# A change to a kernel

A Trainium2 kernel in raw Bass. Each change is traced through the code before it is run; then its result is given, and at the end why.

## The inputs

The reference program's inputs, by name, type and shape:

~~~text
x: float32 [3125, 256]
src: int32 [50000]
dst: int32 [50000]
edge_weight: float32 [50000]
L0_gnn_fc_w: float32 [3, 256, 256]
L0_gnn_fc_b: float32 [3, 256]
L0_gnn_ch_w: float32 [3, 4, 64, 64]
L0_gnn_ch_b: float32 [3, 4, 64]
L0_gnn_mlp_w: float32 [256, 768]
L0_gnn_mlp_b: float32 [256]
L1_gnn_theta_w: float32 [256, 256]
L1_gnn_theta_b: float32 [256]
L1_gnn_phi_w: float32 [256, 256]
L1_gnn_phi_b: float32 [256]
L2_gnn_W: float32 [256, 256]
L2_gnn_a_left: float32 [8, 32]
L2_gnn_a_right: float32 [8, 32]
L3_gnn_thetas: float32 [3, 256, 256]
L3_gnn_phis: float32 [3, 256, 256]
L3_gnn_gammas: float32 [3, 256]
L3_gnn_betas: float32 [3, 256]
~~~

## The kernel

This version passes the check below. Parts that the changes do not touch are left out, as marked.

~~~python
import concourse.bass as bass
from concourse import mybir
from contextlib import ExitStack, contextmanager
F32 = mybir.dt.float32
BF16 = mybir.dt.bfloat16
F16 = mybir.dt.float16
I32 = mybir.dt.int32
ALU = mybir.AluOpType
ACT = mybir.ActivationFunctionType
AX = mybir.AxisListType
ds = bass.ds
P = 128
N = 3125
E = 50000
D = 256
NT = (N + P - 1) // P
NP = NT * P
LAST = N - (NT - 1) * P
GT = 4
NG = -(-E // (P * GT))
SETS = 6
DEEP = 2 * SETS
ET = NG * GT
EP = ET * P
CHAIN = ET
# ... lines 26 to 31 left out
OB = 4
BT = 2 * GT
NB = ET // BT
LO = 32
HI = -(-(N + 1) // LO)
LAYERS = 3
NODE_UNROLL = 5
# ... lines 39 to 42 left out
        self.eng, self.sem, self.n, self.turn, self.per, self.at = eng, sem, 0, 0, 0, 0
# ... lines 44 to 62 left out
def pipelined(total, unroll, eng, *steps, flat=False, head=0):
    most = max(lead for _, lead in steps)
    turns = 0 if flat else (total - head - max(most, 3)) // unroll
    def straight(s):
        for fn, lead in steps:
            if 0 <= s + lead < total:
                fn(s + lead, (s + lead) % unroll, (s + lead) // unroll)
    for s in range(-most, head):
        straight(s)
    if turns:
        with eng.Fori(0, turns) as i:
            for j in range(unroll):
                for fn, lead in steps:
                    fn(i * unroll + (head + j + lead), (j + lead) % unroll, i + (head + j + lead) // unroll)
    for s in range(head + turns * unroll, total):
        straight(s)
class Gathered:
    def __init__(self, sem):
        self.sem, self.before = sem, 0
    def arrived(self, eng, dmas):
        eng.wait_ge(self.sem, dmas * 16 + self.before)
    def close(self, dmas):
        self.before += 16 * dmas
class Stage:
# ... lines 87 to 89 left out
    def sem(self, name):
        self.sems.append(self.stack.enter_context(self.nc.semaphore(f"{self.name}_{name}")))
        return self.sems[-1]
# ... lines 93 to 96 left out
        before, Stage.used = Stage.used, sorted(s.num for s in self.sems)
# ... lines 98 to 107 left out
    def __exit__(self, *a):
        return self.stack.__exit__(*a)
def build(nc, a, out):
    top = ExitStack()
# ... lines 112 to 117 stand in the diff
            return nc.dram_tensor(name, shape, dt).ap()
        def carve(base, *wanted):
            at, made = 0, []
            for shape, dt in wanted:
# ... lines 122 to 125 left out
                v = base[:, at:at + words]
# ... lines 127 to 138 left out
        AGW = AGW_BASE.rearrange("p (t d) -> p t d", d=RW)
        AGG = AGW[:, :, 0:D]
# ... lines 141 to 145 left out
        GBASE, OBASE = WORK[:, 0:SETS * GT * TW], WORK[:, SETS * GT * TW:SETS * GT * TW + OB * GT * RW]
        G, = carve(GBASE, ((SETS * GT, TW), F32))
        O, = carve(OBASE, ((OB, GT, D), F32))
# ... lines 149 to 170 left out
        before = sb("before", [P, P])
# ... lines 172 to 176 left out
        TURNED = sb("TURNED", [P, (3 * LAYERS + 3) * 2 * D])
        MW, TH1, DF1, W2, TH3, DF3 = carve(TURNED, ((LAYERS, 2, D), F32), *[((2, D), F32)] * 3, *[((LAYERS, 2, D), F32)] * 2)
# ... lines 179 to 188 left out
        first_dst, first_src = sb("first_dst", [P, NT], I32), sb("first_src", [P, NT], I32)
# ... lines 190 to 192 left out
        T = dram("table", [NP, D])
        T2 = dram("table_attention", [NP, TW])
        PR = dram("edge_results", [EP + 2, D])
        PA = dram("edge_results_attention", [EP + 1, RW])
        ERT = dram("er_table", [NP, HEADS])
        ERE = dram("er_edges", [EP, HEADS])
        flag_src = dram("flag_src", [EP, 1])
        PRC, PAC = (rows[0:EP, :].rearrange("(p c) d -> p c d", c=CHAIN) for rows in (PR, PA))
        count_src, start_src = sb("count_src", [HI, LO]), sb("start_src", [HI, LO])
# ... lines 202 to 207 stand in the diff
        def one_hot_pairs(eng, dst, key, t, n, width, iota2):
            shape = [P, n // 2, width, 2]
            return eng.tensor_tensor(dst, key[:, ds(t, n)].rearrange("p (a b) -> p a b", b=2).unsqueeze(2).broadcast_to(shape),
                                     iota2[:, 0:width, :].unsqueeze(1).broadcast_to(shape), ALU.is_equal)
        def spread_counts(c, numbers, dst):
            return c.eng.tensor_tensor(dst, rows_of[:, :].unsqueeze(2).broadcast_to([HI, 4, LO]),
                                       numbers[:, :].unsqueeze(1).broadcast_to([HI, 4, LO]), ALU.mult)
        def setup():
# ... lines 216 to 230 left out
            with Stage(nc, "set") as st:
# ... lines 232 to 234 left out
                (zeroed, filled, prev_in, padded, blank, src_in, dst_in, w_in, gcn_in, x_in, rest_in, cast_dst,
                 hot_sem, made, held, summed, wide, gw_made, gw_moved, chain,
                 spread_sem, picked, rooted, masks, xturned, xt, product, scaled, done, stored, row_stored) = (st.sem(n) for n in names)
# ... lines 238 to 508 left out
        def numbers_and_weights_beside(st, name):
# ... lines 510 to 556 left out
            def on_vector(eng):
# ... lines 558 to 573 left out
                def chains(n, w, i):
                    done = n * (steps + 1)
# ... lines 576 to 653 left out
            def on_tensor(eng):
                def extras(g, q, turn):
# ... lines 656 to 670 left out
                    if chain_step(g) is not None:
                        n, w, i = chain_step(g)
                        done = n * (steps + 1)
# ... lines 674 to 708 left out
        def rank_beside(layer):
            first = (layer - 1) * RANKS
            steps = RANKS
            def beside(st, name):
# ... lines 713 to 718 left out
                def at(phase, fn):
# ... lines 720 to 839 left out
        def node_products(name, stage, w1, out1, w2=None, out2=None, gather=None, table=None, table2=None, scatter=None, marks=None,
                          norm=None, crossing=None, keep_turned=False):
            n2 = 0 if w2 is None else w2.shape[2]
            u = NODE_UNROLL
            with Stage(nc, name) as st:
                names = ("staged", "turned", "xt", "made", "moved", "done", "chain", "passed", "stored", "selected", "crossed", "mended",
                         "ends_turned", "carried")
                staged, turned, xt, made, moved, done, chain, passed, stored, selected, crossed, mended, ends_turned, carried = (st.sem(n) for n in names)
                got = gathered[0:NT // u]
# ... lines 849 to 853 left out
                mps = st.stack.enter_context(nc.psum_tensor(f"{name}_m", [P, 4, 512], F32))
# ... lines 855 to 857 left out
                if gather is not None or scatter is not None or marks is not None:
                    @block.gpsimd
                    def _(eng):
                        if gather is not None:
                            rows, index = gather
# ... lines 863 to 866 left out
                        if marks is not None:
                            mark(eng, *marks, scatter_sem)
                        if scatter is not None:
                            source, rows, index = scatter
                            for t in range(NT):
                                eng.wait_ge(done, u + t + 1)
                                eng.indirect_dma_start(rows, bass.IndirectOffsetOnAxis(ap=index[:, t:t + 1], axis=0),
                                                       source[:, t, :], None, bounds_check=EP - 1, oob_is_err=False).then_inc(scatter_sem.sem, 16)
                        if marks is not None or scatter is not None:
                            scatter_sem.arrived(eng, NT)
                @block.vector
                def _(eng):
                    eng.sem_inc(done, u)
                    def select(t, slot, _):
                        eng.wait_ge(crossed, t + 1)
                        eng.tensor_scalar(SEL[:, slot, :], iota_b[:, :], KJ[:, crossing, ds(t, 1)], None, ALU.is_equal).then_inc(selected, 1)
                    if crossing is not None:
                        if norm is None:
                            eng.sem_inc(mended, u)
                        if crossing:
                            eng.wait_ge(ends_turned, 1)
                            run_over_chains(eng, crossing - 1, mps[:, 0, 0:D]).then_inc(carried, 1)
                    def add_up(t, slot, turn):
                        first = 0
                        if gather is not None:
                            got[slot].arrived(eng, turn + 1)
                            eng.wait_ge(crossed, t + (u + 1))
                            mend_max(eng, t, xps[:, t % 2, 0:D], crossing - 1).then_inc(added, 1)
# ... lines 895 to 899 left out
                        if norm:
                            eng.wait_ge(added, t * adds + (adds - 1))
                            eng.sem_inc(apart, 1)
                        eng.bn_stats(BS[:, slot, :], tile_of(X, t)).then_inc(added, 1)
                    def aggregate(t, slot, _):
                        eng.wait_ge(added, t * adds + adds)
                        eng.sem_inc(apart, 1)
# ... lines 907 to 909 left out
                    def apply(t, slot, _):
# ... lines 911 to 917 left out
                    def ahead(t, slot, turn):
                        if gather is not None:
                            got[slot].arrived(eng, turn + 1)
                            eng.wait_ge(crossed, t + (u + 1))
                            eng.tensor_tensor(tile_of(AGG, t), xps[:, t % 2, 0:D], tile_of(AGG, t), ALU.add).then_inc(mended, 1)
                            eng.wait_ge(mended, t + (u + 1))
                        eng.wait_ge(turned, t + 1)
                        stage(eng, t, slot, chain, staged)
                    def behind(t, slot, _):
# ... lines 927 to 937 stand in the diff
                    if crossing is not None:
                        eng.sem_inc(crossed, u)
                        if crossing:
                            turn_ends(eng, mps[:, 0, 0:D]).then_inc(ends_turned, 1)
                            eng.wait_ge(carried, 1)
                            turn_ends_back(eng, mps[:, 1, 0:D]).then_inc(ends_turned, 1)
                            eng.wait_ge(carried, 2)
                    def cross(t, slot, _):
                        eng.wait_ge(selected, t + 1)
                        if norm is None:
# ... lines 948 to 950 left out
                        eng.matmul(xps[:, t % 2, 0:D], SEL[:, slot, :], CARRY if crossing else ENDS, start=True, stop=True).then_inc(crossed, 1)
# ... lines 952 to 958 left out
                    def product(t, slot, _):
                        eng.wait_ge(xt, t + (u + 1))
                        eng.wait_ge(done, t + 2)
                        here = C[:, t, 0:D] if keep_turned else XT[:, slot, :]
                        for k in range(2):
                            last = eng.matmul(mps[:, t % 4, 0:D], here[:, k * P:(k + 1) * P], w1[:, k, :],
                                              start=k == 0, stop=k == 1)
                        if n2:
                            for k in range(2):
# ... lines 968 to 974 stand in the diff
                    eng.sem_inc(xt, u)
                    if crossing:
                        eng.wait_ge(ends_turned, 2)
                        eng.activation(CARRY, mps[:, 1, 0:D], ACT.Copy).then_inc(carried, 1)
                    def ahead(t, slot, _):
                        eng.wait_ge(turned, t + (u + 1))
                        eng.wait_ge(made_free, t + 1)
                        eng.activation(C[:, t, 0:D] if keep_turned else XT[:, slot, :], tps[:, t % 2, 0:D], ACT.Copy).then_inc(xt, 1)
                    def behind(t, slot, _):
# ... lines 984 to 990 stand in the diff
                        eng.activation(root[:, slot:slot + 1], root[:, slot:slot + 1], ACT.Sqrt).then_inc(rooted, 1)
                    def keep(t, slot, _):
                        eng.wait_ge(factors, t * 2 + 2)
                        eng.activation(tile_of(X, t), tile_of(X, t), ACT.Identity,
                                       bias=shift[:, slot:slot + 1], scale=factor[:, slot:slot + 1]).then_inc(staged, 1)
# ... lines 996 to 1012 stand in the diff
            if scatter is not None or marks is not None:
                scatter_sem.close(NT)
        def tile_of(view, t):
            return view[:, ds(t, 1), :].rearrange("p o d -> p (o d)") if not isinstance(t, int) else view[:, t, :]
        def stage_gcn(layer):
            def stage(eng, t, slot, chain, staged):
                eng.scalar_tensor_tensor(TMP2[:, slot, :], tile_of(AGG, t), norm_in[:, ds(t, 1)], CHB[:, layer, :],
# ... lines 1020 to 1023 left out
        def gcn_table(layer):
            def out1(eng, t, slot, ps):
                return eng.activation(TMP[:, slot, :], ps, ACT.Copy, scale=norm_out[:, ds(t, 1)])
            def out2(eng, t, slot, ps, done):
                eng.tensor_tensor(tile_of(X, t), ps[:, D:2 * D], tile_of(X, t), ALU.add)
                eng.scalar_tensor_tensor(tile_of(AGG, t), GB[:, layer, :], norm_out[:, ds(t, 1)], TMP[:, slot, :],
                                         ALU.mult, ALU.add).then_inc(done, 1)
            return out1, out2
        def nothing_beside(st, name):
            return {}
        def edge_pass(name, index, ops, mask, weighted, beside=nothing_beside, picks=()):
            op0, op1 = ops
            sets = SETS if weighted or picks else DEEP
            U = 2 * sets
            more, = carve(AGW_BASE, ((SETS * GT, D), F32))
            def slot(g, k):
# ... lines 1040 to 1049 stand in the diff
                moved, linked = (st.sem(n) for n in ("moved", "linked"))
                if weighted:
                    mv = st.stack.enter_context(nc.psum_tensor(f"{name}_mv", [P, 4, 2 * D], F32))
                if picks:
                    keyed, laid, spread, hots, used = (st.sem(n) for n in ("keyed", "laid", "spread", "hots", "used"))
                    rows_ps = st.stack.enter_context(nc.psum_tensor(f"{name}_pr", [P, 2, 512], F32))
                    made_ps = st.stack.enter_context(nc.psum_tensor(f"{name}_pm", [P, 4, 512], F32))
                side = beside(st, name)
                flat = side.get("flat", True)
                def beside_on(engine, eng):
                    return side[engine](eng) if engine in side else ([], [])
                block = st.block()
# ... lines 1062 to 1075 stand in the diff
                        q = g % sets
                        if g >= sets and weighted:
                            eng.wait_ge(moved, 2 * (g - sets + 1))
                        elif g >= sets:
# ... lines 1080 to 1087 stand in the diff
                        if i < len(picks):
                            eng.wait_ge(laid, i + 1)
                            if i >= 2:
                                eng.wait_ge(hots, (i - 1) * BITS)
                            eng.matmul(rows_ps[:, i % 2, 0:P], ones[:, :], diag[:, i % 2, :], start=True, stop=True).then_inc(spread, 1)
                    def pick(g, q, turn):
                        if g not in pick_of:
                            return
                        i = pick_of[g]
# ... lines 1097 to 1099 left out
                        if i >= 4:
                            eng.wait_ge(linked, (picks[i - 4] + 1) * GT + 8)
                        for c in range(BITS):
                            eng.wait_ge(hots, i * BITS + c + 1)
                            for j in range(c * CH, (c + 1) * CH):
                                n = P if j < NT - 1 else LAST
                                last = eng.matmul(made_ps[:, i % 4, 0:D], hot_rows[0:n, i % 2, j, :], AGG[0:n, j, :], start=j == 0, stop=j == NT - 1)
# ... lines 1107 to 1109 left out
                    if steps:
                        pipelined(NG, U, eng, *steps, flat=flat)
                    if "tensor_end" in side:
                        side["tensor_end"](eng)
# ... lines 1114 to 1124 stand in the diff
                    early, late = beside_on("scalar", eng)
                    steps = [*early, *([(move, 0)] if weighted else []), *late]
                    if steps:
                        pipelined(NG, U, eng, *steps, flat=flat)
                @block.vector
                def _(eng):
                    eng.sem_inc(linked, 8)
                    def link(g, q, turn):
                        for k in range(GT):
# ... lines 1134 to 1140 stand in the diff
                                    eng.wait_ge(used, (pick_of[g] + 1) * BITS)
                                    here = made_ps[:, pick_of[g] % 4, 0:D]
                            else:
                                if k % 2 == 0:
                                    eng.wait_ge(moved, g * 2 + (k // 2 + 1))
                                here = mv[:, 2 * (q % 2) + k // 2, k % 2 * D:(k % 2 + 1) * D]
                            if k == 0 and isinstance(g, int) and g == 0:
                                eng.tensor_copy(O[:, 0, 0, :], here).then_inc(linked, 1)
                                continue
                            eng.wait_ge(linked, g * GT + (k + 8))
                            behind = O[:, q % OB, k - 1, :] if k else O[:, (q - 1) % OB, GT - 1, :]
                            eng.scalar_tensor_tensor(O[:, q % OB, k, :], behind, mask[:, ds(g * GT + k, 1)], here, op0, op1).then_inc(linked, 1)
                    def lay_out(g, q, turn):
                        if g in pick_of:
                            i = pick_of[g]
# ... lines 1156 to 1158 left out
                    def one_hots(g, q, turn):
                        if g in pick_of:
                            i = pick_of[g]
                            eng.wait_ge(spread, i + 1)
                            for c in range(BITS):
                                if i >= 2:
                                    eng.wait_ge(used, (i - 2) * BITS + c + 1)
                                at = slice(c * CH, (c + 1) * CH)
                                eng.tensor_tensor(hot_rows[:, i % 2, at, :], rows_ps[:, i % 2, 0:P].unsqueeze(1).broadcast_to([P, CH, P]),
                                                  key[:, at].unsqueeze(2).broadcast_to([P, CH, P]), ALU.is_equal).then_inc(hots, 1)
                    if picks:
                        eng.tensor_copy(node_of[:, :], index.rearrange("p (g k) -> p g k", k=GT)[:, :, GT - 1]).then_inc(keyed, 1)
                        eng.tensor_scalar(key[:, :], iota_b[:, 0:NT], float(P), iota_p[:, 0:1], ALU.mult, ALU.add).then_inc(keyed, 1)
                        eng.wait_ge(keyed, 2)
                    picking = [(lay_out, 7), (one_hots, 5)] if picks else []
                    early, late = beside_on("vector", eng)
                    pipelined(NG, U, eng, *early, *picking, (link, 0), *late, flat=flat, head=0 if flat else U)
                    if "vector_end" in side:
# ... lines 1177 to 1182 stand in the diff
            u = NODE_UNROLL
            SELS, CARRY, HALVES = carve(GBASE, ((u, P), F32), ((D,), F32), ((2, P), F32))
            with Stage(nc, name) as st:
                names = ("chain", "selected", "crossed", "mended", "ends_turned", "carried", "turned", "evicted", "rooted", "normed",
                         "made", "moved", "stored", "spread", "rooted_rows", "scaled_rows", "done")
                (chain, selected, crossed, mended, ends_turned, carried, turned, evicted, rooted, normed,
                 made, moved, stored, spread, rooted_rows, scaled_rows, done) = (st.sem(n) for n in names)
                got = gathered[0:NT // u]
                ps = st.stack.enter_context(nc.psum_tensor(f"{name}_ps", [P, 4, 512], F32))
# ... lines 1192 to 1194 left out
                def _(eng):
                    rows, index = gather
                    for t in range(NT):
                        got[t % u].arrived(eng, t // u)
                        eng.indirect_dma_start(AGG[:, t, :], None, rows,
                                               bass.IndirectOffsetOnAxis(ap=index[:, t:t + 1], axis=0)).then_inc(got[t % u].sem, 16)
                @block.tensor
                def _(eng):
                    turn_ends(eng, ps[:, 0, 0:D]).then_inc(ends_turned, 1)
                    eng.wait_ge(carried, 1)
                    turn_ends_back(eng, ps[:, 1, 0:D]).then_inc(ends_turned, 1)
                    eng.wait_ge(carried, 2)
                    def cross(t):
# ... lines 1208 to 1210 left out
                        eng.matmul(ps[:, 2 + t % 2, 0:D], SELS[:, t % u, :], CARRY, start=True, stop=True).then_inc(crossed, 1)
                    def turn(t):
# ... lines 1213 to 1216 left out
                        for k in range(2):
                            at = slice(k * P, (k + 1) * P)
# ... lines 1219 to 1226 left out
                    for t in range(NT):
                        if t % u == 0:
                            eng.wait_ge(normed, (t // u + 1) * 2)
                        if t >= 4:
                            eng.wait_ge(moved, t - 3)
# ... lines 1232 to 1238 left out
                def _(eng):
# ... lines 1240 to 1251 left out
                    if w1 is None:
                        for c in range(NT // u):
                            at = slice(c * u, (c + 1) * u)
# ... lines 1255 to 1260 left out
                def _(eng):
                    c = Count(eng, chain)
                    def select(t):
# ... lines 1264 to 1271 left out
                    run_over_chains(eng, 1, ps[:, 0, 0:D]).then_inc(carried, 1)
                    for t in range(u):
                        select(t)
                    for t in range(NT):
                        got[t % u].arrived(eng, t // u + 1)
                        eng.wait_ge(crossed, t + 1)
                        mend_max(eng, t, ps[:, 2 + t % 2, 0:D], 1).then_inc(mended, 1)
# ... lines 1279 to 1289 left out
                    eng.sem_inc(rooted, 1)
# ... lines 1291 to 1295 left out
                    eng.sem_inc(rooted, 1)
                    if w1 is not None:
                        for t in range(NT):
                            eng.wait_ge(made, t + 1)
                            eng.tensor_copy(AGG[:, t, :], ps[:, t % 4, 0:D]).then_inc(moved, 1)
                        return
                    def rows_of(k):
                        for t in range(k * u, (k + 1) * u):
                            eng.wait_ge(made, t + 1)
                            eng.tensor_tensor(X[:, t, :], ps[:, t % 4, 0:D], X[:, t, :], ALU.add).then_inc(moved, 1)
                        eng.wait_ge(moved, (k + 1) * u)
# ... lines 1307 to 1312 left out
                        at = slice(k * u, (k + 1) * u)
                        c.link(eng.tensor_scalar(RST[:, at], MV[:, at, 1], EPS, None, ALU.add))
                        eng.sem_inc(spread, 1)
                    def factors_of(k):
                        at = slice(k * u, (k + 1) * u)
                        eng.wait_ge(rooted_rows, k + 1)
                        c.link(eng.reciprocal(RST[:, at], RST[:, at]))
                        c.link(eng.scalar_tensor_tensor(NMR[:, at], MV[:, at, 0], -1.0, RST[:, at], ALU.mult, ALU.mult))
                        eng.sem_inc(scaled_rows, 1)
# ... lines 1322 to 1324 left out
                            factors_of(k - 1)
                    factors_of(NT // u - 1)
                @block.sync
# ... lines 1328 to 1347 stand in the diff
                def steps_on(engine):
                    def steps(eng):
                        lists = [side[engine](eng) for side in sides if engine in side]
# ... lines 1351 to 1355 left out
        def own_term_beside(w, bias=None):
            def beside(st, name):
                made, moved = st.sem("own_made"), st.sem("own_moved")
                own = st.stack.enter_context(nc.psum_tensor(f"{name}_own", [P, 2, 512], F32))
                def on_tensor(eng):
                    def multiply(g, q, turn):
                        if g < NT:
                            if g >= 2:
                                eng.wait_ge(moved, g - 1)
# ... lines 1365 to 1370 left out
                def on_scalar(eng):
                    def move(g, q, turn):
                        if g < NT:
                            eng.wait_ge(made, g + 1)
                            eng.activation(C[:, g, 0:D], own[:, g % 2, 0:D], ACT.Copy).then_inc(moved, 1)
# ... lines 1376 to 1378 left out
        def copy_to(dst):
            def out1(eng, t, slot, ps):
                return eng.activation(tile_of(dst, t), ps, ACT.Copy)
            return out1
        def flow_l0():
            for l in range(LAYERS):
                edge_pass(f"e{l}", SRCI, (ALU.mult, ALU.add), NST, True, rank_beside(l) if l else numbers_and_weights_beside)
                if l < LAYERS - 1:
                    out1, out2 = gcn_table(l + 1)
                    node_products(f"n{l + 1}", stage_gcn(l), GW[:, l + 1], out1, MW[:, l], out2,
                                  gather=(PR, end_sum), table=(AGG, T), crossing=0)
                else:
                    def out1(eng, t, slot, ps):
                        return eng.activation(TMP[:, slot, :], ps, ACT.Copy)
                    def out2(eng, t, slot, ps, done):
                        eng.tensor_tensor(tile_of(X, t), TMP[:, slot, :], tile_of(X, t), ALU.add).then_inc(done, 1)
                    node_products("n3", stage_gcn(l), MW[:, l], out1, None, out2, gather=(PR, end_sum), crossing=0)
# ... lines 1396 to 1402 stand in the diff
            W1, W2_ = BT + 1, BT + 2
            raw = YBASE[:, 0:ET * HEADS]
            HW = HEADS * W2_
            ER, WL, WM, EM, run, zed, lrelu, score, prob, DEN, low_by, same_by, scaled_row, first_i, er_first = carve(
                AGW_BASE, ((ET + 2, HEADS), F32), ((NB, W2_), F32), ((NB, W2_), F32), ((2, 2, HW), F32), ((HW,), F32),
# ... lines 1408 to 1411 left out
            U = SETS
            with Stage(nc, "att") as st:
                got = gathered[0:SETS]
                stored = [st.sem(f"stored{b}") for b in range(OB)]
                names = ("raw_in", "first", "er_in", "flags_in", "masks", "packed", "chain", "scored", "expd", "dens", "rowed", "weighed", "linked",
                         "dens_in", "rescaled", "made")
                (raw_in, first, er_in, flags_in, masks, packed, chain, scored, expd, dens, rowed, weighed, linked,
                 dens_in, rescaled, made) = (st.sem(n) for n in names)
# ... lines 1420 to 1423 left out
                def _(eng):
                    eng.dma_start(raw, ERE.rearrange("(p c) h -> p (c h)", p=P)).then_inc(raw_in, 16)
                    eng.wait_ge(masks, 1)
                    eng.dma_start(LOWE[:, :], flag_src.rearrange("(p c) o -> p (c o)", p=P)).then_inc(flags_in, 16)
                    def store(b, q, turn):
                        eng.wait_ge(rowed, b + 1)
                        for h in range(2):
                            eng.wait_ge(linked, b * BT + (h + 1) * GT)
                            eng.dma_start(PAC[:, ds(b * BT + h * GT, GT), :], OA[:, q % 2, h * GT:(h + 1) * GT, :]).then_inc(stored[q % 2 * 2 + h], 16)
                    pipelined(NB, U, eng, (store, 0), flat=True)
                    for k in range(OB):
                        eng.wait_ge(stored[k], 16 * -(-(NG - k) // OB))
                @block.gpsimd
                def _(eng):
                    eng.wait_ge(first, 1)
                    eng.indirect_dma_start(er_first, None, ERT, bass.IndirectOffsetOnAxis(ap=first_i, axis=0)).then_inc(er_in, 16)
                    for g in range(NG):
# ... lines 1441 to 1443 left out
                        for k in range(GT):
                            t = g * GT + k
                            eng.indirect_dma_start(G[:, q * GT + k, :], None, T2,
                                                   bass.IndirectOffsetOnAxis(ap=SRCI[:, t:t + 1], axis=0)).then_inc(got[q].sem, 16)
# ... lines 1448 to 1479 left out
                def _(eng):
# ... lines 1481 to 1501 left out
                    def soft(b, q, turn):
                        i = q % 2
                        if not (isinstance(b, int) and b == 0):
                            eng.tensor_copy(heads(EM[:, i, 0])[:, :, 0:1], heads(EM[:, 1 - i, 1])[:, :, BT:W1]).then_inc(chain, 1)
                            eng.wait_ge(chain, b * 5)
                        eng.wait_ge(packed, b + 1)
                        eng.tensor_tensor_scan(run, low_by[:, i, 0:HW], EM[:, i, 0], LOW, ALU.add, ALU.max).then_inc(chain, 1)
                        if not isinstance(b, int) or b >= 2:
                            eng.wait_ge(rowed, b - 1)
                        eng.wait_ge(chain, b * 5 + 1)
                        rev = slice(None, None, -1)
                        eng.tensor_tensor_scan(EM[:, i, 1, rev], low_by[:, i, 1:HW + 1][:, rev], run[:, rev],
                                               LOW, ALU.add, ALU.max).then_inc(chain, 1)
                        eng.wait_ge(chain, b * 5 + 2)
                        er = ER[:, ds(b * BT, W2_), :].rearrange("p t h -> p h t").unsqueeze(1).broadcast_to([P, 2, HEADS, W2_])
                        eng.tensor_tensor(zed.rearrange("p k (h t) -> p k h t", h=HEADS), EM[:, i].rearrange("p k (h t) -> p k h t", h=HEADS),
                                          er, ALU.add).then_inc(chain, 1)
                        eng.wait_ge(chain, b * 5 + 3)
                        eng.scalar_tensor_tensor(lrelu, zed, 0.2, zed, ALU.mult, ALU.max).then_inc(chain, 1)
                        eng.wait_ge(chain, b * 5 + 4)
                        if not isinstance(b, int) or b >= 2:
                            eng.wait_ge(expd, b * 2 - 2)
                        eng.tensor_tensor(score[:, i], lrelu[:, 0], lrelu[:, 1], ALU.subtract).then_inc(scored, 1)
                    def gather_up(b, q, turn):
                        i = q % 2
                        at_start = isinstance(b, int) and b == 0
                        eng.wait_ge(expd, b * 2 + 2)
                        p = heads(pp[:, i, 0:HW])
                        eng.tensor_tensor(heads(prob[:, i])[:, :, 0:1], heads(prob[:, i])[:, :, 0:1], heads(DEN[:, 1 - i])[:, :, BT:W1], ALU.mult).then_inc(dens_in, 1)
                        if not at_start:
                            eng.wait_ge(linked, b * BT)
                            eng.tensor_tensor(scaled_row.rearrange("p (h c) -> p h c", h=HEADS),
                                              OA[:, 1 - i, BT - 1, 0:D].rearrange("p (h c) -> p h c", h=HEADS),
                                              p[:, :, 0:1].broadcast_to([P, HEADS, D // HEADS]), ALU.mult).then_inc(rescaled, 1)
                        eng.wait_ge(dens_in, b + 1)
                        if not isinstance(b, int) or b >= 2:
                            eng.wait_ge(rowed, b - 1)
                        eng.tensor_tensor_scan(DEN[:, i], same_by[:, i], prob[:, i], 0.0, ALU.mult, ALU.add).then_inc(dens, 1)
                        for h in range(2):
                            if h == 0 and not at_start:
                                eng.wait_ge(linked, b * BT)
                            for k in range(2):
                                s = (2 * q + h) % SETS * GT + 2 * k
                                rows = G[:, s:s + 2, 0:D].rearrange("p t (h c) -> p t h c", h=HEADS)
                                w = p[:, :, 1 + h * GT + 2 * k:1 + h * GT + 2 * k + 2].rearrange("p h t -> p t h")
                                last = eng.tensor_tensor(gp[:, 2 * h + k].rearrange("p t (h c) -> p t h c", h=HEADS), rows,
                                                         w.unsqueeze(3).broadcast_to([P, 2, HEADS, D // HEADS]), ALU.mult)
                                last.then_inc(made, 1)
                            eng.wait_ge(made, b * 4 + (h + 1) * 2)
                            eng.sem_inc(weighed, 1)
                            if not isinstance(b, int) or b >= 2:
                                eng.wait_ge(stored[i * 2 + h], turn * (U // 2 * 16) + q // 2 * 16)
                            for k in range(GT):
                                t = h * GT + k
                                here = gp[:, 2 * h + k // 2, k % 2, :]
                                if at_start and t == 0:
                                    eng.tensor_copy(OA[:, i, t, 0:D], here).then_inc(linked, 1)
                                    continue
                                if t == 0:
                                    eng.wait_ge(rescaled, b)
                                else:
# ... lines 1563 to 1569 stand in the diff
                got[q].close(GT * ((NG - q + SETS - 1) // SETS))
        def attention_nodes(w1, table):
            u = NODE_UNROLL
            ONE = 4 * u
            with Stage(nc, "comb") as st:
                names = ("chain", "expd", "scored", "turned", "back", "maxed", "weights", "weighted", "selected", "crossed", "filled",
                         "weighed", "summed", "added", "spread", "rooted_rows", "scaled_rows", "staged", "xturned", "xt", "made", "moved", "moved_last",
                         "stored")
                (chain, expd, scored, turned, back, maxed, weights, weighted, selected, crossed, filled,
                 weighed, summed, added, spread, rooted_rows, scaled_rows, staged, xturned, xt, made, moved, moved_last,
                 stored) = (st.sem(n) for n in names)
# ... lines 1581 to 1590 left out
                mps = st.stack.enter_context(nc.psum_tensor("comb_m", [P, 2, 512], F32))
# ... lines 1592 to 1600 left out
                def _(eng):
                    for t in range(NT):
                        got = gathered[t // u]
                        eng.indirect_dma_start(YW[:, t, :], None, PA, bass.IndirectOffsetOnAxis(ap=end_sum[:, t:t + 1], axis=0)).then_inc(got.sem, 16)
                @block.tensor
                def _(eng):
# ... lines 1607 to 1623 left out
                    def product(t, slot, _):
                        eng.wait_ge(xt, t + 1)
                        if t - 2 >= ONE:
                            eng.wait_ge(moved_last, t - 1 - ONE)
# ... lines 1628 to 1691 left out
                def _(eng):
# ... lines 1693 to 1708 left out
                    def select(t):
# ... lines 1710 to 1713 left out
                    def scores(k):
                        T = chunk(k)
# ... lines 1716 to 1725 left out
                        eng.sem_inc(scored, 1)
                    def shares(k):
                        T = chunk(k)
# ... lines 1729 to 1738 left out
                        eng.sem_inc(weighed, 1)
                    def join(k):
                        T = chunk(k)
# ... lines 1742 to 1752 left out
                        eng.sem_inc(spread, 1)
                    def factors_of(k):
                        T = chunk(k)
# ... lines 1756 to 1758 left out
                        eng.sem_inc(scaled_rows, 1)
# ... lines 1760 to 1776 left out
                        factors_of(k)
                    for t in range(ONE, NT):
                        eng.wait_ge(made, t + 1)
# ... lines 1780 to 1793 stand in the diff
            def out2(eng, t, slot, ps, done):
                eng.tensor_copy(tile_of(C[:, :, D:RW], t), ps[:, D:D + 2 * HEADS]).then_inc(done, 1)
            def own_term(eng, t):
                return eng.tensor_tensor(tile_of(AGG, t), tile_of(C[:, :, 0:D], t), tile_of(AGG, t), ALU.add)
            def positive(eng, t):
                return eng.scalar_tensor_tensor(tile_of(X, t), tile_of(AGG, t), 0.0, tile_of(X, t), ALU.max, ALU.add)
            node_products("n5", None, W2, copy_to(C[:, :, 0:D]), WA, out2, table=(C[:, :, 0:TW], T2), table2=(C[:, :, TW:RW], ERT),
                          scatter=(C[:, :, TW:RW], ERE, first_dst), gather=(PR, end_max), norm=(own_term, positive), crossing=1)
# ... lines 1802 to 1835 left out
~~~

## The check

Each version is built for the chip and then run in the instruction-level simulator with its race detector on. The run must end, and the outputs must be finite and agree with the reference within bounds. A version can fail by a data race, a semaphore race, a deadlock, NaN or inf, wrong values, a read of memory that it has not written, or a refusal by the build. The simulator fills memory that was never written with NaN and refuses most reads of bytes that still belong to an earlier tile.

## Change 1, to the kernel above

~~~diff
--- before.py
+++ after.py
@@ -112,6 +112,7 @@
     Stage.used = []
     with top:
         gathered = [Gathered(top.enter_context(nc.semaphore(f"gathered_{k}"))) for k in range(DEEP)]
+        tails = [Gathered(top.enter_context(nc.semaphore(f"tail_{k}"))) for k in range(GT)]
         def sb(name, shape, dt=F32):
             return top.enter_context(nc.sbuf_tensor(name, shape, dt))
         def dram(name, shape, dt=F32):
@@ -202,6 +203,7 @@
         count_dst, start_dst, small = (v[0:HI] for v in carve(ROWSUMS, ((LO,), F32), ((LO,), F32), ((LO + 2,), F32)))
         pick, rows_of = sb("pick", [HI, NT]), sb("rows_of", [HI, 4])
         START, CNT, HAS, LASTE, T1, T2_, T3 = range(7)
+        CHUNKS = [slice(k, k + NODE_UNROLL) for k in range(0, NT - NODE_UNROLL, NODE_UNROLL)] + [slice(NT - NODE_UNROLL, NT - 1), slice(NT - 1, NT)]
         def one_hot(eng, dst, key, t, n, width):
             return eng.tensor_tensor(dst, key[:, ds(t, n)].unsqueeze(2).broadcast_to([P, n, width]),
                                      iota_b[:, 0:width].unsqueeze(1).broadcast_to([P, n, width]), ALU.is_equal)
@@ -927,11 +929,12 @@
                         eng.wait_ge(moved, t + 1)
                         eng.wait_ge(made, t + 1)
                         out2(eng, t, slot, mps[:, t % 4, :], done)
-                    selecting = [] if crossing is None else [(select, 7)]
+                    selecting = [] if crossing is None else [(select, 7 if norm is None else 10)]
+                    finishing = [] if out2 is None else [(behind, 0)]
                     if norm is None:
-                        pipelined(NT, u, eng, *selecting, (ahead, 2), (behind, 0), flat=True)
+                        pipelined(NT, u, eng, *selecting, (ahead, 2), *finishing, flat=True)
                     else:
-                        pipelined(NT, u, eng, *selecting, (add_up, 5), (apply, 2), (aggregate, 4), (behind, 0), flat=True)
+                        pipelined(NT, u, eng, *selecting, (add_up, 8), (apply, 5), (aggregate, 7), *finishing, flat=True)
                 @block.tensor
                 def _(eng):
                     eng.sem_inc(turned, u)
@@ -968,7 +971,7 @@
                                 last = eng.matmul(mps[:, t % 4, D:D + n2], here[:, k * P:(k + 1) * P], w2[:, k, :],
                                                   start=k == 0, stop=k == 1)
                         last.then_inc(made, 1)
-                    crosses = [] if crossing is None else [(cross, 6 if norm is not None else 3)]
+                    crosses = [] if crossing is None else [(cross, 9 if norm is not None else 3)]
                     pipelined(NT, u, eng, *crosses, (turn, 1), (product, 0), flat=True)
                 @block.scalar
                 def _(eng):
@@ -984,7 +987,7 @@
                         eng.wait_ge(made, t + 1)
                         eng.wait_ge(done, t + 1)
                         eng.sem_inc(passed, 1)
-                        out1(eng, t, slot, mps[:, t % 4, 0:D]).then_inc(moved, 1)
+                        out1(eng, t, slot, mps[:, t % 4, 0:D]).then_inc(done if out2 is None else moved, 1)
                     made_free = done
                     def square_root(t, slot, _):
                         eng.wait_ge(aggregated, t * 2 + 2)
@@ -996,17 +999,17 @@
                     if norm is None:
                         pipelined(NT, u, eng, (ahead, 1), (behind, 0), flat=True)
                     else:
-                        pipelined(NT, u, eng, (square_root, 3), (keep, 2), (ahead, 1), (behind, 0), flat=True)
+                        pipelined(NT, u, eng, (square_root, 6), (keep, 3), (ahead, 1), (behind, 0), flat=True)
                 tables = [x for x in (table, table2) if x is not None]
                 if tables:
                     @block.sync
                     def _(eng):
-                        for k in range(NT // u):
-                            eng.wait_ge(done, u + (k + 1) * u)
+                        for at in CHUNKS:
+                            eng.wait_ge(done, u + at.stop)
                             for src, dst in tables:
-                                eng.dma_start(dst[k * u * P:(k + 1) * u * P, :].rearrange("(t p) d -> p t d", p=P),
-                                              src[:, k * u:(k + 1) * u, :]).then_inc(stored, 16)
-                        eng.wait_ge(stored, NT // u * 16 * len(tables))
+                                eng.dma_start(dst[at.start * P:at.stop * P, :].rearrange("(t p) d -> p t d", p=P),
+                                              src[:, at, :]).then_inc(stored, 16)
+                        eng.wait_ge(stored, len(CHUNKS) * 16 * len(tables))
             if gather is not None:
                 for g in got:
                     g.close(NODE_UNROLL)
@@ -1040,10 +1043,11 @@
                 at = g % sets * GT + k
                 return G[:, at, 0:D] if at < SETS * GT else more[:, at - SETS * GT, :]
             pick_of = {g: i for i, g in enumerate(picks)}
+            assert NG - 1 not in pick_of
             CH, BITS = 5, NT // 5
             hot_rows, diag, node_of, key = carve(YBASE, ((2, NT, P), F32), ((2, P), F32), ((NG,), F32), ((NT,), F32))
             def dmas(g):
-                return sum(GT - (k in pick_of) for k in range(g % sets, g + 1, sets))
+                return sum(GT - (k in pick_of) for k in range(g % sets, min(g, NG - 2) + 1, sets))
             with Stage(nc, name) as st:
                 got = gathered[0:sets]
                 stored = [st.sem(f"stored{b}") for b in range(OB // 2)]
@@ -1062,14 +1066,21 @@
                 @block.sync
                 def _(eng):
                     def store(g, q, turn):
-                        if g % 2:
+                        if g == NG - 2:
+                            eng.wait_ge(linked, g * GT + (GT + 8))
+                            eng.dma_start(PRC[:, g * GT:(g + 1) * GT, :], O[:, g % OB, :, :]).then_inc(stored[g % OB // 2], 16)
+                        elif g == NG - 1:
+                            for k in range(GT):
+                                eng.wait_ge(linked, g * GT + (k + 9))
+                                eng.dma_start(PRC[:, g * GT + k:g * GT + k + 1, :], O[:, g % OB, k:k + 1, :]).then_inc(stored[g % OB // 2], 16)
+                        elif g % 2:
                             eng.wait_ge(linked, g * GT + (GT + 8))
                             pair = O[:, g % OB - 1:g % OB + 1, :, :].rearrange("p g k d -> p (g k) d")
                             eng.dma_start(PRC[:, (g - 1) * GT:(g + 1) * GT, :], pair).then_inc(stored[g % OB // 2], 16)
                     early, late = beside_on("sync", eng)
                     pipelined(NG, U, eng, *early, (store, 0), *late, flat=flat)
                     for b in range(OB // 2):
-                        eng.wait_ge(stored[b], 16 * -(-(NG // 2 - b) // (OB // 2)))
+                        eng.wait_ge(stored[b], 16 * (-(-(NG // 2 - b) // (OB // 2)) + (GT if b == (NG - 1) % OB // 2 else 0)))
                 @block.gpsimd
                 def _(eng):
                     for g in range(NG):
@@ -1080,8 +1091,9 @@
                             eng.wait_ge(linked, GT * (g - sets + 1) + 8)
                         for k in range(GT - (g in pick_of)):
                             t = g * GT + k
+                            landed = tails[k].sem if g == NG - 1 else got[q].sem
                             eng.indirect_dma_start(slot(g, k), None, T,
-                                                   bass.IndirectOffsetOnAxis(ap=index[:, t:t + 1], axis=0)).then_inc(got[q].sem, 16)
+                                                   bass.IndirectOffsetOnAxis(ap=index[:, t:t + 1], axis=0)).then_inc(landed, 16)
                 @block.tensor
                 def _(eng):
                     def spread_nodes(i):
@@ -1114,11 +1126,14 @@
                 @block.scalar
                 def _(eng):
                     def move(g, q, turn):
-                        got[g % sets].arrived(eng, dmas(g))
+                        if g < NG - 1:
+                            got[g % sets].arrived(eng, dmas(g))
                         for h in range(2):
                             eng.wait_ge(linked, g * GT + (2 * h + 2))
                             bank = mv[:, 2 * (q % 2) + h, :]
                             for k in range(2):
+                                if g == NG - 1:
+                                    tails[2 * h + k].arrived(eng, 1)
                                 last = eng.activation(bank[:, k * D:(k + 1) * D], slot(g, 2 * h + k), ACT.Copy,
                                                       scale=WE[:, ds(g * GT + (2 * h + k), 1)])
                             last.then_inc(moved, 1)
@@ -1134,7 +1149,9 @@
                             if k == 0 and g >= OB and g % 2 == 0:
                                 eng.wait_ge(stored[g % OB // 2], g // OB * 16)
                             if not weighted:
-                                if k == 0:
+                                if g == NG - 1:
+                                    tails[k].arrived(eng, 1)
+                                elif k == 0:
                                     got[g % sets].arrived(eng, dmas(g))
                                 here = slot(g, k)
                                 if k == GT - 1 and g in pick_of:
@@ -1177,6 +1194,8 @@
                         side["vector_end"](eng)
             for q in range(sets):
                 got[q].close(dmas(NG - 1 - (NG - 1 - q) % sets))
+            for tail in tails:
+                tail.close(1)
         CT = C[:, :, 0:D].rearrange("p t (k n) -> p t k n", k=2)
         BNS, BMV, BF = sb("BNS", [P, 2, 7, 6]), sb("BMV", [P, 2, 2]), sb("BF", [P, 2, 2])
         def batch_norm(name, layer, gather, w1=None, table=None, out_rows=None):
@@ -1328,20 +1347,19 @@
                 def _(eng):
                     for k in range(NT // u):
                         if w1 is not None:
-                            eng.wait_ge(moved, (k + 1) * u)
-                            eng.dma_start(table[k * u * P:(k + 1) * u * P, :].rearrange("(t p) d -> p t d", p=P),
-                                          AGG[:, k * u:(k + 1) * u, :]).then_inc(stored, 16)
+                            for at in CHUNKS[k:] if k == NT // u - 1 else CHUNKS[k:k + 1]:
+                                eng.wait_ge(moved, at.stop)
+                                eng.dma_start(table[at.start * P:at.stop * P, :].rearrange("(t p) d -> p t d", p=P),
+                                              AGG[:, at, :]).then_inc(stored, 16)
                             continue
                         rows = slice(k * u, min((k + 1) * u, NT - 1))
                         eng.wait_ge(done, (k + 1) * u)
                         eng.dma_start(out_rows[rows.start * P:rows.stop * P, :].rearrange("(t p) d -> p t d", p=P), X[:, rows, :]).then_inc(stored, 16)
                     if w1 is None:
                         eng.dma_start(out_rows[(NT - 1) * P:N, :], X[0:LAST, NT - 1, :]).then_inc(stored, 16)
-                    eng.wait_ge(stored, (NT // u + (w1 is None)) * 16)
+                    eng.wait_ge(stored, len(CHUNKS) * 16)
             for g in got:
                 g.close(u)
-        def nothing_else(eng, t, slot, ps, done):
-            eng.sem_inc(done, 1)
         def all_beside(*parts):
             def beside(st, name):
                 sides = [part(st, name) for part in parts]
@@ -1396,7 +1414,7 @@
         def flow_l1():
             def add_bias(eng, t):
                 return eng.tensor_tensor(tile_of(X, t), tile_of(X, t), MB[:, :], ALU.add)
-            node_products("n4", None, DF1, copy_to(AGG), None, nothing_else, table=(AGG, T), norm=(add_bias,), marks=(first_src, flag_src),
+            node_products("n4", None, DF1, copy_to(AGG), table=(AGG, T), norm=(add_bias,), marks=(first_src, flag_src),
                           keep_turned=True)
             edge_pass("e3", SRCI, (ALU.add, ALU.max), LOWE, False, all_beside(order_beside, own_term_beside(TH1, B1)))
         def attention_pass():
@@ -1563,7 +1581,13 @@
                                     eng.wait_ge(linked, b * BT + t)
                                 eng.scalar_tensor_tensor(OA[:, i, t, 0:D], OA[:, i, t - 1, 0:D] if t else scaled_row,
                                                          NST[:, ds(b * BT + t, 1)], here, ALU.mult, ALU.add).then_inc(linked, 1)
-                    pipelined(NB, U, eng, (soft, 1), (gather_up, 0), flat=True)
+                    for b in range(-1, NB):
+                        if b + 1 < NB - 1:
+                            soft(b + 1, (b + 1) % U, (b + 1) // U)
+                        if b >= 0:
+                            gather_up(b, b % U, b // U)
+                        if b + 1 == NB - 1:
+                            soft(b + 1, (b + 1) % U, (b + 1) // U)
                     eng.wait_ge(flags_in, 16)
                     c.link(eng.tensor_scalar(LOWE[:, :], LOWE[:, :], LOW, None, ALU.mult))
             for q in range(SETS):
@@ -1780,14 +1804,14 @@
                         eng.tensor_copy(AGG[:, t, :], mps[:, t % 2, 0:D]).then_inc(moved_last, 1)
                 @block.sync
                 def _(eng):
-                    for k in range(NT // u):
-                        if k * u < ONE:
-                            eng.wait_ge(moved, (k + 1) * u)
+                    for at in CHUNKS:
+                        if at.start < ONE:
+                            eng.wait_ge(moved, at.stop)
                         else:
-                            eng.wait_ge(moved_last, u)
-                        eng.dma_start(table[k * u * P:(k + 1) * u * P, :].rearrange("(t p) d -> p t d", p=P),
-                                      AGG[:, k * u:(k + 1) * u, :]).then_inc(stored, 16)
-                    eng.wait_ge(stored, NT // u * 16)
+                            eng.wait_ge(moved_last, at.stop - ONE)
+                        eng.dma_start(table[at.start * P:at.stop * P, :].rearrange("(t p) d -> p t d", p=P),
+                                      AGG[:, at, :]).then_inc(stored, 16)
+                    eng.wait_ge(stored, len(CHUNKS) * 16)
             for k in range(NT // u):
                 gathered[k].close(u)
         def flow_l2():
~~~

### Trace

1. Inventory, in diff order.
 - `tails`: four top-level semaphores beside the twelve `gathered`.
 - `CHUNKS`: NT = 25, unroll 5, giving 0:5, 5:10, 10:15, 15:20, 20:24, 24:25, six slices.
 - `node_products` vector: `select` 7→10 when normed, `add_up` 5→8, `apply` 2→5, `aggregate` 4→7; `behind` only if `out2` exists.
 - Tensor: `cross` 6→9. Scalar: `square_root` 3→6, `keep` 2→3; `out1` increments `done` if no `out2`.
 - Sync there, in `batch_norm` and in `attention_nodes`: stores by `CHUNKS`.
 - `edge_pass`: last group (g = 97, NG = 98) gathers onto `tails`, and is stored tile by tile.
 - `nothing_else` goes; n4 passes no `out2`.
 - Attention: the last `soft` is issued after `gather_up(47)`.

2. Chunk stores. In `node_products`, `done` starts at 5, so `wait_ge(done, u + at.stop)` asks 10, 15, 20, 25, 29, 30. The final count is 30. Shapes: the last chunk is rows 3072:3200 as [128, 1, D] against `src[:, 24:25, :]`, inside NP = 3200. The end wait is 6 · 16 · tables, which is every DMA issued. In `batch_norm` with `w1`, k = 0..3 give one slice each and `CHUNKS[4:]` gives two: six. Without `w1`, five plus the tail row store: also six, so `len(CHUNKS) * 16` fits both. In `attention_nodes` ONE = 20: the first four wait on `moved` 5..20, the last two on `moved_last` 4 and 5, and five increments arrive there.

3. Edge stores. Pairs are (0,1)…(94,95), then 96 alone, then four stores of 97. `stored[0]` gets pairs 0, 2, …, 46 (24), g = 96 (96 % 4 // 2 = 0) and four more: 29. The wait gives ceil(49/2) + 4 = 29, since 97 % 4 // 2 = 0. `stored[1]` gets 24, and ceil(48/2) = 24. Link at g = 96 waits `stored[0]` ≥ 24·16, exactly the earlier pairs; the store of 96 follows that link, so it cannot help meet the wait. Tile (97, k) is linked at 8 + 388 + k + 1, which is `g * GT + (k + 9)`. Both DMA sides are [128, 1, 256].

4. Gather counts. `dmas(97)` stops at 96; with sets = 6 the terms are k = 1, 7, …, 91, sixteen groups, and `close` for q = 1 uses the same call. With sets = 12 the terms end at 85. Each tail receives one DMA of 16 per pass and `close(1)` adds 16 to `before`. The Trainium skill (DMA: Bandwidth & Descriptors) says only the full 16 means that the data landed; each wait asks that full amount, with one DMA in flight per tail semaphore. Are all four awaited in each form? Weighted: `tails[2 * h + k]` for both h and k, ahead of each activation. Unweighted: `tails[k]` in link for every k. Slot reuse still has the untouched `moved` or `linked` wait before the gathers. `assert NG - 1 not in pick_of` depends on unprinted `picks`; nothing visible contradicts it. Could g be symbolic? `if g % 2` and the list index `got[g % sets]` already need Python integers.

5. Weighted move at g = 97 keeps `wait_ge(linked, g*GT + (2h+2))`, meaning links of group 95 for the same bank. The link reads only after `moved`, issued after both activations, so bank sharing stays ordered.

6. Normed leads: is a five-slot buffer overrun? `apply(t+5)` now runs at vector step t, ahead of `behind(t)`. `behind(t-1)` proves only `keep(t-1)` finished, so the old ordering for `shift` and `factor` slot t % 5 is gone, and n4 has no `behind` at all. The body of `apply` is unprinted. What remains in the print is the root it consumes: `square_root(t+5)` is at scalar step t−1, while `keep(t)` is at step t−3 on the same engine. The skill's PSUM page calls the ScalarE queue strict FIFO, and `move` already signals two activations by its last one. Thus `rooted` for t+5 comes after `keep(t)` has read its factors. The slot is closed, given that `apply` consumes the root behind `rooted`.

7. Other slots: `add_up(t+5)` to `aggregate(t)` is still four steps apart and `aggregate(t+5)` to `apply(t)` still three, on one engine. SEL: `select(t)` waits `crossed` ≥ t+1 with 5 preset, hence `cross(t-5)` done.

8. Cycle search for n5, vector step s.
 - `select(s+10)` needs `cross(s+5)`, tensor step s−4.
 - `add_up(s+8)` needs `cross(s+8)`, tensor step s−1, behind `turn(s-1)` and `product(s-2)`. Those need `keep(s-1)` (factors from vector step s−6), and `done` = s, i.e. tile s−6.
 - `apply(s+5)` needs the root at scalar step s−1, from `aggregate(s+5)` at vector step s−2.
 - `behind(s)` needs `moved(s)`, scalar step s, after `square_root(s+6)`, from vector step s−1, and `ahead(s+1)`, whose turn follows `cross(s+9)`, selected at s−1.
 Every need points backwards. In the prologue, `select(5)` at s = −5 follows `add_up(0)` at s = −8, which already needs `cross(0)`. No cycle.

9. n4 `done`: two engines now raise it, vector's preset 5 and scalar's `out1`. Can a scalar increment stand in for the preset? `ahead(0)` on scalar waits `done` ≥ 1 first, so the preset precedes all scalar increments. `product(t)` at `done` ≥ t+2 means tile t−4 evacuated from bank t % 4. Sync's AGG reads follow completed activations. The printed reader of `moved` was `behind`, which is absent with it. No printed call uses `nothing_else`.

10. Attention order. All softs 0..48 and gathers 0..48 run once; at b = 47 `gather_up(47)` precedes `soft(48)`. Could `gather_up(47)` wait for soft 48? It asks `expd` ≥ 96 (block 47), `rowed` ≥ 46 and the store of block 45. Might scalar put row 45 behind exp 48? `soft(48)` itself waits `rowed` ≥ 47, and exp 48 needs that soft, so row 46 already had to precede exp 48. `chain` is raised only in `soft`, so its 5b counts hold. Buffers alternate: 47 uses index 1, 48 index 0; the carry from `EM[:, 1, 1]` is untouched by `gather_up`.

11. Weighing. No certain fault appears. The riskiest new access is the write of `shift`/`factor` by `apply(t+5)` while `keep(t)` may read; `square_root(...).then_inc(rooted, 1)`, queued behind `keep(t)`, closes it. Residual doubt lies in unprinted `apply` and `picks`. The forecast is a pass.

Verdict before the run: it passes the check (chance of passing: 84 in 100).

### Result

The version passed the check. It also gave the right result on a Trainium2 chip.

## Why change 1 passed

A near version failed with a data race:

~~~text
PsumBankConflict: PSUM bank conflict (core 0): DVE READ(e0_mv) and the earlier Activation WRITE(e0_mv) both use PSUM bank 2, partitions 0-31, and nothing orders them: the earlier instruction is Activation instruction #489 and engine DVE is only synchronized with Activation instructions through #488.
Prior Instruction I-3650 : ACT Activation wait:S[e0_tail1]>=16 out=[dt.float32@e0_mv_set+1280:[[2048, 128], [1, 256]]] in=[dt.float32@WORK_set+1320:[[10688, 128], [1, 256]], 0, dt.float32@WE_set+389:[[392, 128], [1, 1]], 0] func=ActivationFunctionType.Copy  update:S[e0_moved]++1
[cut]
~~~

From that version to this one (the hunks that bear on the fault; 5 others are left out):

~~~diff
--- before.py
+++ after.py
@@ -1134,9 +1134,8 @@
                             for k in range(2):
                                 if g == NG - 1:
-                                    eng.wait_ge(tails[2 * h + k], 16)
+                                    tails[2 * h + k].arrived(eng, 1)
                                 last = eng.activation(bank[:, k * D:(k + 1) * D], slot(g, 2 * h + k), ACT.Copy,
                                                       scale=WE[:, ds(g * GT + (2 * h + k), 1)])
-                                if k or g == NG - 1:
-                                    last.then_inc(moved, 1)
+                            last.then_inc(moved, 1)
                     early, late = beside_on("scalar", eng)
                     steps = [*early, *([(move, 0)] if weighted else []), *late]
@@ -1160,7 +1159,5 @@
                                     here = made_ps[:, pick_of[g] % 4, 0:D]
                             else:
-                                if g == NG - 1:
-                                    eng.wait_ge(moved, g * 2 + (k + 1))
-                                elif k % 2 == 0:
+                                if k % 2 == 0:
                                     eng.wait_ge(moved, g * 2 + (k // 2 + 1))
                                 here = mv[:, 2 * (q % 2) + k // 2, k % 2 * D:(k % 2 + 1) * D]
~~~

The easiest place to break was PSUM sharing between `move` and `link` in the last group. Each 512-float bank of `mv` holds two halves. The tail waits now stand between the two activations that fill one bank, so a signal raised after the first would release VectorE while ScalarE still has to write the second half.

This version keeps `last.then_inc(moved, 1)` outside the k loop, after both activations. `link` waits once per bank: `if k % 2 == 0:` with `eng.wait_ge(moved, g * 2 + (k // 2 + 1))`. For g = 97 that is 195 for the first bank, reached only when both halves are written.

The near version raised `moved` on each activation of the last group and waited for `g * 2 + (k + 1)`. Its first wait, also 195, was met after the first half. The message fits: output offset 1280 is 2·512 + 256, the second half of bank 2; WE offset 389 is 97·4 + 1. DVE was ordered only through #488, while #489 wrote that half. The DVE instruction is not printed; it is likely `link` with k = 0 reading the first half.

Different columns do not help: the message orders by bank and partitions. The Trainium skill's PSUM page likewise reports `PSUM_COLLISION` for ScalarE write against VectorE read on one bank and quadrant, disjoint columns included. The near version on a chip: not run.

The trace in hindsight. The forecast was right. Step 5 decided it: `moved` is "issued after both activations", though step 11 ranked another access as riskiest.

Step 6 is false in "`behind(t-1)` proves only `keep(t-1)` finished": it waits for `out1` of tile t−1, at scalar step t−1, and `keep(t+2)` is queued ahead of it there. So where `behind` exists, the slot ordering is not gone; in n4 there is no `behind` to give it.

Step 6 also rests on the unprinted body of `apply`, step 4 on unprinted `picks`. Step 10's "`chain` is raised only in `soft`" rests on left-out lines, since a later `c.link(...)` is printed without its definition. The pass settles the `picks` assertion and shows no fault in the simulator at the other two places.

To carry over. When waits or signals are made finer inside a loop that fills one PSUM bank in parts on the same partitions, check that the reader on the other engine is still released only after the bank's last write, or that each later write waits for that reader, even if it reads other columns.
